# A change to a kernel

A Trainium2 kernel in raw Bass. Each change is traced through the code before it is run; then its result is given, and at the end why.

## The inputs

From the reference program:

~~~python
kernel_name = 'mk_macaron_d1_jaxref_r8_98bd3e'
~~~

The reference program's inputs, by name, type and shape:

~~~text
L0_attn_hidden_states: float32 [2, 1024, 512]
L0_attn_w_qkv: float32 [768, 512]
L0_attn_b_qkv: float32 [768]
L0_attn_w_dense: float32 [512, 512]
L0_attn_b_dense: float32 [512]
L0_ffn_w1: float32 [1792, 512]
L0_ffn_mean_w1: float32 [1792, 512]
L0_ffn_w2: float32 [512, 1792]
L0_ffn_mean_w2: float32 [512, 1792]
L0_ffn_w3: float32 [1792, 512]
L0_ffn_mean_w3: float32 [1792, 512]
~~~

## The kernel

This version passes the check below. Parts that the changes do not touch are left out, as marked.

~~~python
import numpy as np
import concourse.bass as bass
from concourse import mybir
F32 = mybir.dt.float32
F16 = mybir.dt.float16
BF16 = mybir.dt.bfloat16
I32 = mybir.dt.int32
I8 = mybir.dt.int8
ALU = mybir.AluOpType
ACT = mybir.ActivationFunctionType
AX = mybir.AxisListType
P = 128
BATCH, SEQ, HID, INTER = 2, 1024, 512, 1792
HEAD, KV_HEADS, Q_PER_KV = 16, 8, 4
TOKEN_TILES = BATCH * SEQ // P
SEQ_TILES = SEQ // P
HB = HID // P
# ... lines 18 to 21 left out
GROUPS = BATCH * KV_HEADS
QW = Q_PER_KV * HEAD
QC, KC = KV_HEADS * QW, KV_HEADS * HEAD
ROT = QC + KC
QKV = ROT + KC
ROWS = 3 * HEAD
MROWS = ROWS + 2
# ... lines 29 to 35 left out
BUF = 4
# ... lines 37 to 69 left out
PAIR_PIECES = [r for r, (kind, _) in enumerate(PIECES) if kind == "pair"]
NPAIR = len(PAIR_PIECES)
WIDE_TURNS = [
# ... lines 73 to 80 left out
SINGLE_TURNS = [
# ... lines 82 to 90 left out
TURN = turns(SINGLE_TURNS, [])
WIDE = turns(WIDE_TURNS, [("qk", 0, o) for o in range(3)])
# ... lines 93 to 96 left out
def build(nc, x_in, w1t, m1t, w3t, m3t, w2t, m2t, wqkvt, b_qkv, wdt, b_d, cos_in, sin_in, out):
    from contextlib import ExitStack
    RADD, RMAX = bass.bass_isa.ReduceOp.add, bass.bass_isa.ReduceOp.max
    ctx = ExitStack()
    base = 16512
    def at(name, shape, dt, offset):
        return nc.alloc_sbuf_tensor_at(name, shape, dt, offset=base + offset)
# ... lines 104 to 112 left out
    B0 = X0 + TOKEN_TILES * HID * 4
    C0 = B0 + 35840
    D0 = C0 + 35840
# ... lines 116 to 135 left out
    ident = at("ident", [P, P], F32, K0)
# ... lines 137 to 146 left out
    part = at("part", [P, 4, 2], F32, K0 + 2368)
    allr = at("allr", [P, 4, 2], F32, K0 + 2400)
    wc = at("wc", [P, 5, 6], F32, K0 + 3008)
    scal = at("scal", [P, 8], F32, K0 + 2528)
    rec = at("rec", [P, 4, Q_PER_KV], F32, K0 + 2560)
    rowmaxes = [at(f"rowmax{i}", [P, SEQ_TILES + SEQ_TILES // 2, 2, 2], F32, K0 + a) for i, a in enumerate((2624, 3712))]
    nm = at("nm", [P, 2, 2, 2, SEQ_TILES], F16, K0 + 2816)
# ... lines 154 to 157 left out
    wq = [at("wq_hi", [P, HB, QKV], F16, B0), at("wq_lo", [P, HB, QKV], F16, B0 + 6144)]
    wq_raw = at("wq_raw", [P, HB * QKV], F32, B0 + 12288)
    xt5 = [at("xt5_hi", [P, HB, CHUNK], F16, B0 + 12288), at("xt5_lo", [P, HB, CHUNK], F16, B0 + 16384)]
    xt6 = [at("xt6_hi", [P, HB, CHUNK], F16, B0 + 24576), at("xt6_lo", [P, HB, CHUNK], F16, B0 + 28672)]
    bq = at("bq", [P, QKV], F32, B0 + 32768)
    W0 = C0 + 8192
    R0 = B0 + 57344
    qkv_raw = [at(f"qkv_raw{i}", [P, QKV], F32, R0 + i * 3072) for i in range(2)]
    rot = [at(f"rot{i}", [P, ROT], F32, R0 + 6144 + i * 2560) for i in range(2)]
    rot_s = at("rot_s", [P, ROT], F32, R0 + 11264)
    v_all = at("v_all", [P, TOKEN_TILES, KV_HEADS, HEAD], F32, W0)
    vs = [at(f"vs{i}", [P, SEQ_TILES, 32], F32, W0 + 8192 + i * 1024) for i in range(BUF)]
    assert R0 + 13824 <= D0 and W0 + 12288 <= R0
    parts_q = at("parts_q", [P, TOKEN_TILES, KV_HEADS * Q_PER_KV, 64], F16, 0)
    parts_k = at("parts_k", [P, TOKEN_TILES, KV_HEADS, 64], F16, 65536)
    context = at("context", [P, SEQ_TILES, KV_HEADS // 2, BATCH, 2 * QW], F32, 0)
# ... lines 174 to 185 stand in the diff
    w1b, w3b, w2b = halves(w1b_all, 0, HB), halves(w32b_all, 0, HB), halves(w32b_all, 2 * W_T, IT)
    assert 57344 + 2 * W_T == X0
    ffn2 = working("b", 8192)
    xt1b = [at("xt1b_hi", [P, HB, CHUNK], F16, 0), at("xt1b_lo", [P, HB, CHUNK], F16, 4096)]
    ps = ctx.enter_context(nc.psum_tensor("ps", [P, 8, 512], F32))
    GATE, UP, DOWN, LNT = 0, 1, 2, 6
    PAIR_BANK, SINGLE_BANK, CTX_BANK = 4, 6, 7
    spill = nc.dram_tensor("spill", [P, 6 * W_T // 2], F16)
    def sem(name):
        return ctx.enter_context(nc.semaphore(name))
    x_loaded = [sem(f"x_loaded{i}") for i in range(CHUNKS)]
    w_loaded = [sem(f"w_loaded{i}") for i in range(15)]
    m_loaded = [sem(f"m_loaded{i}") for i in range(15)]
    tables_loaded, wq_loaded, wd_loaded = sem("tables_loaded"), sem("wq_loaded"), sem("wd_loaded")
    spilled, w1_back, w32_back = sem("spilled"), sem("w1_back"), sem("w32_back")
    consts_ready = sem("consts_ready")
    ones_ready = sem("ones_ready")
    diff_ready, diff2_ready = sem("diff_ready"), sem("diff2_ready")
    sign_ready, abs_ready = sem("sign_ready"), sem("abs_ready")
    bmax_ready = sem("bmax_ready")
    part_ready = sem("part_ready")
    allr_ready = sem("allr_ready")
    weff_ready = sem("weff_ready")
    whi_ready, wlo_ready = sem("whi_ready"), sem("wlo_ready")
    dve_chain = sem("dve_chain")
    pool_chain = sem("pool_chain")
    xnorm_ready = sem("xnorm_ready")
    lnt_full = sem("lnt_full")
    xhi_ready, xlo_ready = sem("xhi_ready"), sem("xlo_ready")
    gate_full, up_full, down_full = sem("gate_full"), sem("up_full"), sem("down_full")
    silu_ready, h_ready = sem("silu_ready"), sem("h_ready")
    hhi_ready, hlo_ready = sem("hhi_ready"), sem("hlo_ready")
    resid_ready = sem("resid_ready")
    out_stored = sem("out_stored")
    qkv_full, raw_ready = sem("qkv_full"), sem("raw_ready")
    turned_ready, rot_ready, sum_ready, v_ready = sem("turned_ready"), sem("rot_ready"), sem("sum_ready"), sem("v_ready")
    qkhi_ready, qklo_ready, kpad_ready = sem("qkhi_ready"), sem("qklo_ready"), sem("kpad_ready")
    vs_ready = sem("vs_ready")
    qkt_full = sem("qkt_full")
    pair_full, single_full = sem("pair_full"), sem("single_full")
    pair_taken, single_taken, wide_taken = sem("pair_taken"), sem("single_taken"), sem("wide_taken")
    max_step = sem("max_step")
# ... lines 228 to 235 stand in the diff
    def first_tile(t):
        return first_h[:, 2 * (t % 2):2 * (t % 2) + 2, 2 * P * (t // 2):2 * P * (t // 2 + 1)]
    def first_split(t, j):
        return first_hs[:, 2 * (t % 2) + j, 4 * P * (t // 2):4 * P * (t // 2 + 1)]
    def slice_of(w, t, p):
        if w < 2:
            return t.rearrange("p (a b) -> p a b", a=HB)[:, :, 2 * P * p:2 * P * (p + 1)]
# ... lines 243 to 245 left out
    def x_tiles_ready(eng, n):
        if n < 4:
            eng.wait_ge(x_loaded[n], 16)
        elif n < 8:
            eng.wait_ge(resid_ready, TPC * (n - 4) + TPC)
        else:
            eng.wait_ge(x2_ready, TPC * (n - 8) + TPC)
    def xt_of(n):
        return {5: xt5, 6: xt6, 7: xt1}.get(n) or (xt0 if n % 2 == 0 else (xt1b if n >= 8 else xt1))
    LN_AT = {4: 4, 8: 5, 12: 6}
    def taken(use):
# ... lines 257 to 262 stand in the diff
    def _(sp):
        x_rows = x_in.rearrange("(n p) h -> p n h", p=P)
        out_rows = out.rearrange("(n p) h -> p n h", p=P)
        def load_x(c):
            sp.dma_start(x[:, TPC * c:TPC * (c + 1), :], x_rows[:, TPC * c:TPC * (c + 1), :]).then_inc(x_loaded[c], 16)
        load_x(0)
        sources = [(w1t, m1t), (w3t, m3t), (w2t, m2t)]
        def load_piece(w, p, which):
# ... lines 271 to 274 left out
            sp.dma_start(to.rearrange("p (t n) -> p t n", t=per), src[:, per * p:per * (p + 1), :])\
# ... lines 276 to 281 left out
        sp.dma_start(cos[:, :, :], cs[0]).then_inc(tables_loaded, 16)
        sp.dma_start(sin[:, :, :], cs[1]).then_inc(tables_loaded, 16)
        for c in range(1, CHUNKS):
            sp.wait_ge(wlo_ready, 2 * SLICES + 2 * c)
            load_x(c)
        sp.wait_ge(whi_ready, 3 * SLICES)
        sp.wait_ge(wlo_ready, 3 * SLICES)
        sp.dma_start(spill.ap(), w_all[:, :]).then_inc(spilled, 16)
        sp.wait_ge(down_full, IT)
        sp.dma_start(wq_raw[:, :].rearrange("p (t n) -> p t n", t=HB), wqkvt.rearrange("(t p) n -> p t n", p=P))\
            .then_inc(wq_loaded, 16)
# ... lines 293 to 299 stand in the diff
            for n in range(4):
                i, b = divmod(n, 2)
                at_row = 64 * b + ROWS + i
# ... lines 303 to 308 stand in the diff
        sp.wait_ge(pv_full, NU * GROUPS)
        sp.wait_ge(single_taken, len(TURN))
        sp.dma_start(w32b_all[:, :], spill.ap()[:, W_T:3 * W_T]).then_inc(w32_back, 16)
        for c in range(CHUNKS):
            sp.wait_ge(resid_ready, TOKEN_TILES + TPC * (c + 1))
            sp.dma_start(out_rows[:, TPC * c:TPC * (c + 1), :], x[:, TPC * c:TPC * (c + 1), :]).then_inc(out_stored, 16)
        sp.wait_ge(out_stored, 16 * CHUNKS)
    @block.gpsimd
    def _(pool):
        steps = [0]
        def chain(ins):
            steps[0] += 1
            ins.then_inc(pool_chain, 1)
            pool.wait_ge(pool_chain, steps[0])
        chain(nc.gpsimd.memset(ident[:, :], 0.0))
        chain(nc.gpsimd.memset(ident16[:, :], 0.0))
        chain(nc.gpsimd.memset(negmask[:, :], 0.0))
        chain(nc.gpsimd.memset(shifted[:, :], 0.0))
        for m in (ident, ident16):
# ... lines 328 to 339 left out
        def down_difference(p):
# ... lines 341 to 344 left out
            nc.gpsimd.tensor_tensor(out=st, in0=st, in1=wbase[slot][:, p * cols:(p + 1) * cols],
                                    op=ALU.subtract).then_inc(diff2_ready, 1)
        def over_partitions(w):
            pool.wait_ge(part_ready, w + 1)
            nc.gpsimd.partition_all_reduce(allr[:, w, 0:1], part[:, w, 0:1], P, RADD).then_inc(allr_ready, 1)
            nc.gpsimd.partition_all_reduce(allr[:, w, 1:2], part[:, w, 1:2], P, RMAX).then_inc(allr_ready, 1)
# ... lines 351 to 358 left out
        H2 = HEAD // 2
        pool.wait_ge(tables_loaded, 48)
        pool.wait_ge(spilled, 16)
        s3 = rot_s[:, :].rearrange("p (h d) -> p h d", d=HEAD)
        for i in range(TOKEN_TILES):
            raw = qkv_raw[i % 2][:, 0:ROT].rearrange("p (h d) -> p h d", d=HEAD)
            pool.wait_ge(raw_ready, i + 1)
            if i:
                pool.wait_ge(sum_ready, i)
            for lo in (0, H2):
                table = sin[:, i % SEQ_TILES, lo:lo + H2].unsqueeze(1).to_broadcast([P, ROT // HEAD, H2])
                nc.gpsimd.tensor_tensor(out=s3[:, :, lo:lo + H2], in0=raw[:, :, H2 - lo:HEAD - lo], in1=table,
# ... lines 371 to 377 stand in the diff
            if g >= GROUPS:
                return
            b, kv = divmod(g, KV_HEADS)
            if g == 0:
                pool.wait_ge(ones_ready, 2 * BUF)
            pool.wait_ge(v_ready, SEQ_TILES * (b + 1))
            if g >= BUF:
                pool.wait_ge(pv_full, NU * (g - BUF + 1))
            nc.gpsimd.tensor_copy(vs[g % BUF][:, :, 0:HEAD], v_all[:, SEQ_TILES * b:SEQ_TILES * (b + 1), kv, :])\
                .then_inc(vs_ready, 1)
        def mask_unit(g, u):
            if not 0 <= g < GROUPS:
                return
            pool.wait_ge(wide_taken, drained(("scores", g, (u, 1))))
# ... lines 392 to 403 stand in the diff
            mask_unit(k - 1, 6)
    @block.scalar
    def _(act):
        dump = ps[:, DOWN:DOWN + 4, :].rearrange("p a b -> p (a b)")
        score_unit = act.alloc_register("score_unit")
        def magnitude(w, p):
            _, slot, first, n, cols = WEIGHTS[w]
# ... lines 411 to 424 left out
        def split_hi(w, p):
            _, slot, first, n, cols = WEIGHTS[w]
            act.wait_ge(weff_ready, SLICES * w + p + 1)
            nc.scalar.activation(half(w, 0, p), slice_of(w, wbase[slot][:, :], p), ACT.Copy,
                                 scale=wc[:, w, 3:4]).then_inc(whi_ready, 1)
        def ln_hi(n, j):
            act.wait_ge(lnt_full, TPC * n + j + 1)
            nc.scalar.copy(xt_of(n)[0][:, :, j * P:(j + 1) * P],
                           ps[:, LNT + j % 2, :].rearrange("p (a b) -> p a b", a=HB)).then_inc(xhi_ready, 1)
        def first_silu(t):
# ... lines 435 to 438 left out
            nc.scalar.activation(first_tile(t), ps[:, FIRST_BANKS[t % 4], :].rearrange("p (a b) -> p a b", a=2),
                                 ACT.Silu, scale=scal[:, 0:1]).then_inc(silu_ready, 1)
        def first_hi(t):
            act.wait_ge(h_ready, t + 1)
            act.wait_ge(wlo_ready, SLICES + t // 2 + 1)
            nc.scalar.copy(first_split(t, 0).rearrange("p (a b) -> p a b", a=2), first_tile(t)).then_inc(hhi_ready, 1)
# ... lines 445 to 495 left out
        def h_hi(T, u, bufs):
# ... lines 497 to 499 left out
            nc.scalar.copy(bufs["hs"][u][0][:, :], bufs["h"][u][:, :]).then_inc(hhi_ready, 1)
        def ffn(f, bufs):
            for c in range(1 - f, CHUNKS):
# ... lines 503 to 507 left out
                if f == 0 and c == 2:
                    act.wait_ge(dve_chain, WQ_READY)
                    nc.scalar.activation(wq[0][:, :, :].rearrange("p a b -> p (a b)"), wq_raw[:, :], ACT.Copy,
                                         scale=wc[:, 3, 3:4]).then_inc(whi_ready, 1)
# ... lines 512 to 537 left out
        def take_qk(g, o):
# ... lines 539 to 542 left out
            nc.scalar.copy(dst, wide(("qk", g, o))[:, 0, :].bitcast(F16)).then_inc(wide_taken, 1)
        def high_parts(i):
# ... lines 545 to 547 left out
            nc.scalar.copy(parts_q[:, i, :, 0:2 * HEAD].rearrange("p h (s d) -> p h s d", d=HEAD),
                           r[:, 0:nq, :].unsqueeze(2).to_broadcast([P, nq, 2, HEAD])).then_inc(qkhi_ready, 1)
            nc.scalar.copy(parts_k[:, i, :, 0:ROWS].rearrange("p h (s d) -> p h s d", d=HEAD)[:, :, 0:3:2, :],
                           r[:, nq:, :].unsqueeze(2).to_broadcast([P, KV_HEADS, 2, HEAD])).then_inc(qkhi_ready, 1)
# ... lines 552 to 564 left out
        def exps(g, u, pair):
# ... lines 566 to 572 left out
            nc.scalar.activation(probs[u % PBUF][:, 2 * pair:2 * pair + 2, 0:q1 - q0],
                                 wide(("scores", g, (u, pair)))[:, :, 0:q1 - q0], ACT.Exp, scale=score_unit)\
                .then_inc(wide_taken, 1)
        def take_rowmax(g):
# ... lines 577 to 581 left out
            nc.scalar.copy(mrow[:, :], wide(("rowmax", g, 0))[0:8 * SEQ_TILES, 0, :].bitcast(F16)[:, 0:P]).then_inc(wide_taken, 1)
        def take_context(g, c):
# ... lines 584 to 588 left out
            nc.scalar.copy(ctx_sb[:, :], ps[:, CTX_BANK, :]).then_inc(ctx_ready, 1)
        act.reg_load(score_unit, es[0:1, 0:1].bitcast(I32))
        for k in range(GROUPS + 2):
# ... lines 592 to 611 left out
            exps(k - 1, 2, 1)
            exps(k - 1, 3, 0)
            exps(k - 1, 3, 1)
            exps(k - 1, 4, 0)
            exps(k - 1, 4, 1)
            exps(k - 1, 5, 0)
            take_context(k - 1, 0)
# ... lines 619 to 632 stand in the diff
        ffn(1, ffn2)
    @block.vector
    def _(dve):
        steps = [0]
        def chain(ins):
            steps[0] += 1
            ins.then_inc(dve_chain, 1)
            dve.wait_ge(dve_chain, steps[0])
        def norm_stats(n):
# ... lines 642 to 652 left out
            chain(nc.vector.tensor_scalar(var, mean_var[:, m, :, 1], EPS, None, ALU.add))
# ... lines 654 to 661 left out
        def normalised(n):
# ... lines 663 to 665 left out
            for j in range(TPC):
                nc.vector.tensor_scalar(xnorm[j][:, :], x[:, TPC * m + j, :], mean_var[:, m, j, 0:1],
                                        rstd[:, m, j:j + 1], ALU.subtract, ALU.mult).then_inc(xnorm_ready, 1)
# ... lines 669 to 671 left out
        def ln_lo(n, j):
            dve.wait_ge(xhi_ready, TPC * n + j + 1)
            nc.vector.tensor_tensor(out=xt_of(n)[1][:, :, j * P:(j + 1) * P],
                                    in0=ps[:, LNT + j % 2, :].rearrange("p (a b) -> p a b", a=HB),
                                    in1=xt_of(n)[0][:, :, j * P:(j + 1) * P], op=ALU.subtract).then_inc(xlo_ready, 1)
        def base_max(w, p):
            _, slot, first, n, cols = WEIGHTS[w]
            dve.wait_ge(m_loaded[first + p], 16)
            nc.vector.tensor_reduce(bmax[:, first + p:first + p + 1], wbase[slot][:, p * cols:(p + 1) * cols],
                                    AX.X, ALU.max, apply_absolute_value=True).then_inc(bmax_ready, 1)
        def difference(w, p):
# ... lines 683 to 686 left out
            nc.vector.tensor_tensor(out=st, in0=st, in1=wbase[slot][:, p * cols:(p + 1) * cols],
                                    op=ALU.subtract).then_inc(diff_ready, 1)
        def power_of_two(w):
            bound, e, s, inv = (wc[:, w, i:i + 1] for i in (1, 2, 3, 4))
            tmp = wc[:, w, 5:6]
            chain(nc.vector.tensor_scalar(bound, bound, 2.0 ** -30, None, ALU.max))
            chain(nc.vector.tensor_scalar(e.bitcast(I32), bound.bitcast(I32), 23, None, ALU.logical_shift_right))
            chain(nc.vector.tensor_scalar(tmp.bitcast(I32), e.bitcast(I32), -1, 268, ALU.mult, ALU.add))
            chain(nc.vector.tensor_scalar(s.bitcast(I32), tmp.bitcast(I32), 23, None, ALU.logical_shift_left))
            chain(nc.vector.tensor_scalar(tmp.bitcast(I32), e.bitcast(I32), -14, None, ALU.add))
            chain(nc.vector.tensor_scalar(inv.bitcast(I32), tmp.bitcast(I32), 23, None, ALU.logical_shift_left))
        def weight_parts(w):
# ... lines 699 to 702 left out
            nc.vector.tensor_reduce(part[:, w, 1:2], bmax[:, first:first + n], AX.X, ALU.max).then_inc(part_ready, 1)
        def weight_stats(w):
            dve.wait_ge(allr_ready, 2 * (w + 1))
# ... lines 706 to 708 left out
        def effective(w, p):
# ... lines 710 to 713 left out
            nc.vector.scalar_tensor_tensor(out=b, in0=slice_of(w, wsign[:, :], p), scalar=wc[:, w, 0:1],
                                           in1=b, op0=ALU.mult, op1=ALU.add).then_inc(weff_ready, 1)
        def split_lo(w, p):
            _, slot, first, n, cols = WEIGHTS[w]
            dve.wait_ge(whi_ready, SLICES * w + p + 1)
            nc.vector.scalar_tensor_tensor(out=half(w, 1, p), in0=slice_of(w, wbase[slot][:, :], p),
                                           scalar=wc[:, w, 3:4], in1=half(w, 0, p), op0=ALU.mult,
                                           op1=ALU.subtract).then_inc(wlo_ready, 1)
        def first_product(t):
# ... lines 723 to 725 left out
            nc.vector.scalar_tensor_tensor(out=tile, in0=ps[:, FIRST_BANKS[t % 4], :].rearrange("p (a b) -> p a b", a=2),
                                           scalar=scal[:, 1:2], in1=tile, op0=ALU.mult, op1=ALU.mult).then_inc(h_ready, 1)
        def first_lo(t):
            dve.wait_ge(hhi_ready, t + 1)
            dve.wait_ge(h_ready, t + 1)
            nc.vector.tensor_tensor(out=first_split(t, 1).rearrange("p (a b) -> p a b", a=2), in0=first_tile(t),
                                    in1=first_split(t, 0).rearrange("p (a b) -> p a b", a=2),
                                    op=ALU.subtract).then_inc(hlo_ready, 1)
# ... lines 734 to 781 left out
        chain(nc.vector.tensor_tensor(out=scal[:, 2:3], in0=scal[:, 4:5], in1=wc[:, 2, 4:5], op=ALU.mult))
# ... lines 783 to 814 left out
        def ffn(f, bufs):
            for c in range(1 - f, CHUNKS):
# ... lines 817 to 842 left out
                if f == 0 and c == 1:
                    dve.wait_ge(wq_loaded, 16)
                    nc.vector.tensor_reduce(part[:, 3, 1:2], wq_raw[:, :], AX.X, ALU.max, apply_absolute_value=True)
                    nc.vector.memset(part[:, 3, 0:1], 0.0).then_inc(part_ready, 1)
                    dve.wait_ge(allr_ready, 8)
# ... lines 848 to 862 left out
                if f == 0 and c == 2:
                    dve.wait_ge(whi_ready, 3 * SLICES + 1)
                    nc.vector.scalar_tensor_tensor(
                        out=wq[1][:, :, :].rearrange("p a b -> p (a b)"), in0=wq_raw[:, :], scalar=wc[:, 3, 3:4],
                        in1=wq[0][:, :, :].rearrange("p a b -> p (a b)"), op0=ALU.mult,
                        op1=ALU.subtract).then_inc(wlo_ready, 1)
# ... lines 869 to 876 left out
        def add_bias(i):
# ... lines 878 to 882 left out
            nc.vector.scalar_tensor_tensor(
                out=qkv_raw[i % 2][:, :].rearrange("p (s n) -> p s n", s=2), in0=ps[:, b0:b0 + 2, 0:QKV // 2],
                scalar=scal[:, 3:4], in1=bq[:, :].rearrange("p (s n) -> p s n", s=2), op0=ALU.mult,
                op1=ALU.add).then_inc(raw_ready, 1)
        def along(i):
            dve.wait_ge(raw_ready, i + 1)
            factor = cos[:, i % SEQ_TILES, :].unsqueeze(1).to_broadcast([P, ROT // HEAD, HEAD])
            nc.vector.tensor_tensor(out=rot[i % 2][:, :].rearrange("p (h d) -> p h d", d=HEAD),
                                    in0=qkv_raw[i % 2][:, 0:ROT].rearrange("p (h d) -> p h d", d=HEAD), in1=factor,
                                    op=ALU.mult).then_inc(rot_ready, 1)
        def add_turned(i):
            dve.wait_ge(rot_ready, i + 1)
            dve.wait_ge(turned_ready, 2 * (i + 1))
            nc.vector.tensor_tensor(out=rot[i % 2][:, :], in0=rot[i % 2][:, :], in1=rot_s[:, :],
                                    op=ALU.add).then_inc(sum_ready, 1)
        def low_parts(i):
# ... lines 899 to 901 left out
            nc.vector.tensor_tensor(out=parts_q[:, i, :, 2 * HEAD:ROWS], in0=r[:, 0:nq, :],
                                    in1=parts_q[:, i, :, 0:HEAD], op=ALU.subtract).then_inc(qklo_ready, 1)
            nc.vector.tensor_tensor(out=parts_k[:, i, :, HEAD:2 * HEAD], in0=r[:, nq:, :],
                                    in1=parts_k[:, i, :, 0:HEAD], op=ALU.subtract).then_inc(qklo_ready, 1)
# ... lines 906 to 920 left out
        def reduce_piece(k, r):
# ... lines 922 to 927 left out
            if kind == "pair":
# ... lines 929 to 939 left out
                nc.vector.tensor_reduce(dst, src, AX.X, ALU.max).then_inc(pair_taken, 1)
                return
            dve.wait_ge(single_full, k * (NP_ - NPAIR) + [q for q in range(NP_) if q not in PAIR_PIECES].index(r) + 1)
            _, slot, j, _, w = parts[0]
            nc.vector.tensor_reduce(rowmax[:, slot, kind, j:j + 1], ps[:, SINGLE_BANK, 0:w], AX.X, ALU.max)\
                .then_inc(single_taken, 1)
        def split_rowmax(k):
            if k >= GROUPS:
                return
            dve.wait_ge(pair_taken, (k + 1) * NPAIR)
            dve.wait_ge(single_taken, taken(("piece", k, max(r for r in range(NP_) if r not in PAIR_PIECES))))
# ... lines 951 to 957 left out
            top = rowmax[:, 0:SEQ_TILES, :, :].rearrange("p t b j -> p (b j) t")
            hi, lo = (nm[:, i, :, :, :].rearrange("p b j t -> p (b j) t") for i in range(2))
            nc.vector.tensor_scalar(hi, top, -1.0 / M_UNIT, None, ALU.mult).then_inc(max_step, 1)
            dve.wait_ge(max_step, 2 * k + 2)
            nc.vector.scalar_tensor_tensor(out=lo, in0=top, scalar=-1.0 / M_UNIT, in1=hi, op0=ALU.mult,
                                           op1=ALU.subtract).then_inc(nm_ready, 1)
        def normalise(g, c):
            if not 0 <= g < GROUPS:
                return
            b, kv = divmod(g, KV_HEADS)
            dve.wait_ge(ctxt_full, g * 2 + c + 1)
            if c or g:
                dve.wait_ge(single_taken, taken(("ctx", g, 0) if c else ("ctx", g - 1, 1)))
            t = ps[:, SINGLE_BANK, :].rearrange("p (t h d) -> p t h d", t=4, h=Q_PER_KV)
            nc.vector.reciprocal(rec[:, :, :], t[:, :, :, HEAD]).then_inc(rec_ready, 1)
            dve.wait_ge(rec_ready, g * 2 + c + 1)
            at_col = QW * (kv % 2)
            dst = context[:, 4 * c:4 * c + 4, kv // 2, b, at_col:at_col + QW].rearrange("p t (h d) -> p t h d", d=HEAD)
# ... lines 976 to 982 stand in the diff
            reduce_piece(k, 3)
            reduce_piece(k, 4)
            reduce_piece(k, 5)
            reduce_piece(k, 6)
            reduce_piece(k, 7)
            reduce_piece(k, 8)
            reduce_piece(k, 9)
# ... lines 990 to 992 left out
            normalise(k - 2, 0)
# ... lines 994 to 998 left out
            reduce_piece(k, 18)
            reduce_piece(k, 19)
            reduce_piece(k, 20)
            reduce_piece(k, 21)
            normalise(k - 2, 1)
            reduce_piece(k, 22)
# ... lines 1005 to 1020 stand in the diff
                ln_lo(8, 2 * (i - 12))
                ln_lo(8, 2 * (i - 12) + 1)
        ffn(1, ffn2)
    @block.tensor
    def _(pe):
        mm, tr = nc.tensor.matmul, nc.tensor.transpose
        PASSES = ((0, 0), (0, 1), (1, 0))
        def ln_transpose(n, j):
# ... lines 1029 to 1032 left out
            for h in range(HB):
                last = tr(ps[:, LNT + j % 2, h * P:(h + 1) * P], xnorm[j][:, h * P:(h + 1) * P], ident[:, :])
            last.then_inc(lnt_full, 1)
        def up_product(bank, w, xt, t, full):
            for k in range(HB):
                for n, (a, b) in enumerate(PASSES):
                    last = mm(ps[:, bank, :], w[a][:, k, bass.ts(t, P)], xt[b][:, k, :],
                              start=(k == 0 and n == 0), stop=(k == HB - 1 and n == 2))
            last.then_inc(full, 1)
# ... lines 1042 to 1049 left out
        def down(T, t, u, w, bufs, first, last_tile):
# ... lines 1051 to 1053 left out
            for j in range(TPC):
                for n, (a, b) in enumerate(PASSES):
                    last = mm(ps[:, DOWN + j, :], hs[a][:, j * P:(j + 1) * P], w[b][:, t, :],
                              start=(first and n == 0), stop=(last_tile and n == 2))
            last.then_inc(down_full, 1)
        def first_chunk():
# ... lines 1060 to 1074 left out
            for t in range(IT):
# ... lines 1076 to 1078 left out
                for j in range(TPC):
                    for n, (a, b) in enumerate(PASSES):
                        last = mm(ps[:, DOWN + j, :], first_split(t, a)[:, j * P:(j + 1) * P], w2s[b][:, t, :],
                                  start=(t == 0 and n == 0), stop=(t == IT - 1 and n == 2))
                last.then_inc(down_full, 1)
# ... lines 1084 to 1139 left out
        def single_free(use):
            if TURN[use]:
                pe.wait_ge(single_taken, TURN[use])
        def wide_free(use):
            if WIDE[use] > 1:
                pe.wait_ge(wide_taken, WIDE[use] - 1)
        def transpose_qk(g, o):
# ... lines 1147 to 1149 left out
            if o == 0:
                pe.wait_ge(qkhi_ready, 2 * SEQ_TILES * (b + 1))
                pe.wait_ge(qklo_ready, 2 * SEQ_TILES * (b + 1))
# ... lines 1153 to 1155 left out
            for tt in range(SEQ_TILES):
                if o < 2:
                    h = Q_PER_KV * kv + 2 * o
                    src = parts_q[:, SEQ_TILES * b + tt, h:h + 2, :].rearrange("p h c -> p (h c)")
                    last = tr(bank[:, tt * P:(tt + 1) * P], src, ident16[:, :])
                else:
                    for at_row in (0, 64):
                        last = tr(bank[at_row:at_row + 64, tt * P:(tt + 1) * P], parts_k[:, SEQ_TILES * b + tt, kv, :],
                                  ident16[:, :])
            last.then_inc(qkt_full, 1)
        def qkv(i):
# ... lines 1167 to 1173 left out
            if i == 1:
                pe.wait_ge(resid_ready, TOKEN_TILES)
# ... lines 1176 to 1180 left out
            for s in range(2):
                for k in range(HB):
                    for n, (a, b) in enumerate(PASSES):
                        last = mm(ps[:, 2 * (i % 2) + s, 0:QKV // 2], xt[a][:, k, j * P:(j + 1) * P],
                                  wq[b][:, k, s * QKV // 2:(s + 1) * QKV // 2],
                                  start=(k == 0 and n == 0), stop=(k == HB - 1 and n == 2))
            last.then_inc(qkv_full, 1)
# ... lines 1188 to 1201 left out
        def score_piece(k, r):
# ... lines 1203 to 1206 left out
            if r == 0:
                pe.wait_ge(wide_taken, drained(("qk", k, 2)))
            if kind == "pair":
                n = k * NPAIR + PAIR_PIECES.index(r)
                if n:
                    pe.wait_ge(pair_taken, n)
                off = 0
                for qt, slot, j, k0, w in parts:
                    for b in (0, 1):
                        last = partial(PAIR_BANK + b, off, b, v, qt, j, k0, w)
                    off += w
                    if k0 + w == P * (qt + 1):
                        for b in (0, 1):
                            lower(PAIR_BANK + b, off - P, b)
                        for b in (0, 1):
                            last = upper(PAIR_BANK + b, off - P, b)
                last.then_inc(pair_full, 1)
# ... lines 1224 to 1226 left out
            for qt, slot, j, k0, w in parts:
                last = partial(SINGLE_BANK, off, kind, v, qt, j, k0, w)
                if k0 + w == P * (qt + 1):
                    lower(SINGLE_BANK, off + w - P, kind)
                    last = upper(SINGLE_BANK, off + w - P, kind)
                off += w
            last.then_inc(single_full, 1)
        def transpose_rowmax(g):
            if not 0 <= g < GROUPS:
                return
            pe.wait_ge(nm_ready, g + 1)
            wide_free(("rowmax", g, 0))
            bank = wide(("rowmax", g, 0))[0:8 * SEQ_TILES, 0, :].bitcast(F16)
            tr(bank[:, 0:P], nm[:, :, :, :, :].rearrange("p i b j t -> p (i b j t)"), ident16[:, :])\
                .then_inc(mt_full, 1)
        def scores_t(g, u, pair):
            if not 0 <= g < GROUPS:
                return
            q0, q1, _ = unit_cols(u)
            kt = UNITS[u][1]
            v = g % BUF
            if u == 0 and pair == 0:
                pe.wait_ge(m_placed, 64 * g + 64)
            wide_free(("scores", g, (u, pair)))
            bank = wide(("scores", g, (u, pair)))
            for b in (0, 1):
                last = mm(bank[:, b, 0:q1 - q0], ka[v][64 * b:64 * b + MROWS, kt * P:(kt + 1) * P],
                          qa[v][64 * b:64 * b + MROWS, pair, q0:q1], start=True, stop=True)
            last.then_inc(st_full, 1)
        def values(g, u):
            if not 0 <= g < GROUPS:
                return
            c, kt = UNITS[u]
            q0, q1, at = unit_cols(u)
            pe.wait_ge(wide_taken, drained(("scores", g, (u, 1))))
            if u in DIAGONAL:
                pe.wait_ge(diag_ready, g * ND + DIAGONAL.index(u) + 1)
            if u == 0:
                pe.wait_ge(vs_ready, g + 1)
            first = u in (0, 4)
            if first and (c or g):
                pe.wait_ge(ctx_ready, g * 2 + c)
            for h in range(Q_PER_KV):
                last = mm(ps[32 * h:32 * h + 32, CTX_BANK, at:512], vs[g % BUF][:, kt, :],
                          probs[u % PBUF][:, h, 0:q1 - q0], start=first, stop=u in (3, NU - 1))
            last.then_inc(pv_full, 1)
        def transpose_context(g, c):
            if not 0 <= g < GROUPS:
                return
            pe.wait_ge(ctx_ready, g * 2 + c + 1)
            single_free(("ctx", g, c))
            for j in range(4):
                last = tr(ps[:, SINGLE_BANK, j * P:(j + 1) * P], ctx_sb[:, j * P:(j + 1) * P], ident[:, :])
            last.then_inc(ctxt_full, 1)
# ... lines 1281 to 1287 stand in the diff
            score_piece(k, 0)
            scores_t(k - 2, 8, 0)
            score_piece(k, 1)
            transpose_qk(k + 1, 0)
            score_piece(k, 2)
            scores_t(k - 2, 8, 1)
            values(k - 2, 6)
            score_piece(k, 3)
            transpose_rowmax(k - 1)
            scores_t(k - 2, 9, 0)
            score_piece(k, 4)
            scores_t(k - 2, 9, 1)
            values(k - 2, 7)
            score_piece(k, 5)
            scores_t(k - 2, 10, 0)
            values(k - 2, 8)
            score_piece(k, 6)
            scores_t(k - 2, 10, 1)
            values(k - 2, 9)
            score_piece(k, 7)
            scores_t(k - 2, 11, 0)
# ... lines 1309 to 1329 left out
            scores_t(k - 1, 2, 1)
            score_piece(k, 17)
            score_piece(k, 18)
            scores_t(k - 1, 3, 0)
            values(k - 1, 1)
            scores_t(k - 1, 3, 1)
            scores_t(k - 1, 4, 0)
            score_piece(k, 19)
            values(k - 1, 2)
            scores_t(k - 1, 4, 1)
            score_piece(k, 20)
            scores_t(k - 1, 5, 0)
            score_piece(k, 21)
            values(k - 1, 3)
            transpose_context(k - 2, 1)
            scores_t(k - 1, 5, 1)
            score_piece(k, 22)
            scores_t(k - 1, 6, 0)
            score_piece(k, 23)
            values(k - 1, 4)
            score_piece(k, 24)
# ... lines 1351 to 1381 stand in the diff
        ffn(1, ffn2, w1b, w3b, w2b)
    ctx.close()
SLICES = IT // 2
LN_STEPS = 4 + 4 + 3 + 12 + 1
WEIGHT_STEPS = 2 + 6
SCAL_READY = LN_STEPS + WEIGHT_STEPS + 2
WQ_READY = SCAL_READY + 2 * WEIGHT_STEPS + 2 + 2 * LN_STEPS + 1 + 6 + 1
def rotation_tables():
    inv = (1.0 / np.float32(1000000.0) ** (np.arange(0, HEAD, 2, dtype=np.float32) / np.float32(HEAD))).astype(np.float32)
# ... lines 1391 to 1393 left out
def kernel(**inputs):
# ... lines 1395 to 1398 left out
    def by_kind(a):
        a = a.reshape(a.shape[:-1] + (KV_HEADS, QKV // KV_HEADS))
        cut = [a[..., lo:hi].reshape(a.shape[:-2] + (-1,)) for lo, hi in ((0, QW), (QW, QW + HEAD), (QW + HEAD, QW + 2 * HEAD))]
# ... lines 1402 to 1416 left out
~~~

## The check

Each version is built for the chip and then run in the instruction-level simulator with its race detector on. The run must end, and the outputs must be finite and agree with the reference within bounds. A version can fail by a data race, a semaphore race, a deadlock, NaN or inf, wrong values, a read of memory that it has not written, or a refusal by the build. The simulator fills memory that was never written with NaN and refuses most reads of bytes that still belong to an earlier tile.

## Change 1, to the kernel above

~~~diff
--- before.py
+++ after.py
@@ -174,12 +174,15 @@
     QA_AT = (D0, D0 + 8192, B0 + 24576, C0)
     qa = [at(f"qa{i}", [P, 2, SEQ], F16, a) for i, a in enumerate(QA_AT)]
     ka = [at(f"ka{i}", [P, SEQ], F16, a + 4096) for i, a in enumerate(QA_AT)]
-    mrow = at("mrow", [8 * SEQ_TILES, P], F16, C0 + 6144)
+    mrow = at("mrow", [8 * SEQ_TILES, P], F16, B0 + 34816)
     probs = [at(f"probs{i}", [P, Q_PER_KV, 512], F32, B0 + i * 8192) for i in range(PBUF)]
     ctx_sb = at("ctx_sb", [P, 512], F32, B0 + 32768)
-    wd = at("wd", [P, HB, HID], F32, R0)
+    wd_raw = at("wd_raw", [P, HB, HID], F32, R0)
+    wd_at = [at(f"wd_at{i}", [P, 2, HID], F16, a) for i, a in enumerate((D0 + 6144, D0 + 14336, B0 + 30720, C0 + 6144))]
+    wd = [at(f"wd_{n}", [P, HB, HID], F16, R0 + 4096 * i) for i, n in enumerate(("hi", "lo"))]
     bd = at("bd", [P, HID], F32, R0 + 8192)
-    ctx_t = [at(f"ctx_t{i}", [P, HB, P], F32, R0 + 10240 + i * 2048) for i in range(2)]
+    ctx_t = [[at(f"ctx_t{n}{i}", [P, HB, P], F16, R0 + 10240 + i * 2048 + j * 1024) for j, n in enumerate(("hi", "lo"))]
+             for i in range(2)]
     assert R0 + 14336 == D0
     w1b_all = at("w1b_all", [P, W_T], F16, 57344)
     w32b_all = at("w32b_all", [P, 2 * W_T], F16, B0)
@@ -228,8 +231,9 @@
     nm_ready, mt_full, m_placed = sem("nm_ready"), sem("mt_full"), sem("m_placed")
     st_full, diag_ready, pv_full = sem("st_full"), sem("diag_ready"), sem("pv_full")
     ctx_ready, ctxt_full, rec_ready = sem("ctx_ready"), sem("ctxt_full"), sem("rec_ready")
-    dt_full, ctx_t_ready, dense_full, bias_ready, x2_ready = (
-        sem("dt_full"), sem("ctx_t_ready"), sem("dense_full"), sem("bias_ready"), sem("x2_ready"))
+    dt_full, ctx_hi_ready, ctx_lo_ready, dense_full, bias_ready, x2_ready = (
+        sem("dt_full"), sem("ctx_hi_ready"), sem("ctx_lo_ready"), sem("dense_full"), sem("bias_ready"), sem("x2_ready"))
+    wd_scaled, wdhi_ready, wdlo_ready, wd_placed = sem("wd_scaled"), sem("wdhi_ready"), sem("wdlo_ready"), sem("wd_placed")
     block = ctx.enter_context(nc.Block())
     WEIGHTS = [(w1s, 0, 0, 4, INTER), (w3s, 1, 4, 4, INTER), (w2s, 2, 8, 7, 2 * HID)]
     FIRST_BANKS = (GATE, UP, LNT, LNT + 1)
@@ -257,6 +261,10 @@
         return TURN[use] + 1
     def drained(use):
         return WIDE[use] + 1
+    def rows_bank(i):
+        return PAIR_BANK if i < SEQ_TILES else PAIR_BANK + i % 2
+    def dense_bank(i):
+        return PAIR_BANK + 1 if i < SEQ_TILES else i % 2
     def wide(use):
         return ps[:, 2 * (WIDE[use] % 2):2 * (WIDE[use] % 2) + 2, :]
     @block.sync
@@ -293,7 +301,7 @@
         sp.dma_start(bq[:, :], b_qkv.partition_broadcast(P)).then_inc(tables_loaded, 16)
         sp.wait_ge(qklo_ready, 2 * TOKEN_TILES)
         sp.wait_ge(v_ready, TOKEN_TILES)
-        sp.dma_start(wd[:, :, :], wdt.rearrange("(t p) n -> p t n", p=P)).then_inc(wd_loaded, 16)
+        sp.dma_start(wd_raw[:, :, :], wdt.rearrange("(t p) n -> p t n", p=P)).then_inc(wd_loaded, 16)
         sp.dma_start(bd[:, :], b_d.partition_broadcast(P)).then_inc(wd_loaded, 16)
         for g in range(GROUPS):
             sp.wait_ge(wide_taken, drained(("rowmax", g, 0)))
@@ -303,6 +311,11 @@
                 sp.dma_start(qa[g % BUF][at_row:at_row + 1, :, :].rearrange("r j (t q) -> r (j t) q", q=P),
                              mrow[2 * SEQ_TILES * n:2 * SEQ_TILES * (n + 1), :])\
                     .then_inc(m_placed, 16)
+            if g == 2:
+                sp.wait_ge(wdlo_ready, HB)
+                for i in range(2):
+                    for n in range(2):
+                        sp.dma_start(wd[i][:, 2 * n:2 * n + 2, :], wd_at[2 * i + n][:, :, :]).then_inc(wd_placed, 16)
         sp.wait_ge(spilled, 16)
         sp.wait_ge(wide_taken, drained(("qk", GROUPS - 1, 2)))
         sp.dma_start(w1b_all[:, :], spill.ap()[:, 0:W_T]).then_inc(w1_back, 16)
@@ -371,7 +384,9 @@
                                         op=ALU.mult).then_inc(turned_ready, 1)
             if i < BUF:
                 nc.gpsimd.memset(vs[i][:, :, HEAD + 1:32], 0.0).then_inc(ones_ready, 1)
-                nc.gpsimd.memset(vs[i][:, :, HEAD:HEAD + 1], 1.0).then_inc(ones_ready, 1)
+                chain(nc.gpsimd.memset(vs[i][:, :, HEAD:HEAD + 1], 1.0))
+                nc.gpsimd.tensor_scalar(vs[i][:, :, HEAD:HEAD + 1], vs[i][:, :, HEAD:HEAD + 1], wc[:, 4, 4:5], None,
+                                        ALU.mult).then_inc(ones_ready, 1)
             if i % 2 == 0 and i < 8:
                 nc.gpsimd.memset(parts_k[:, 4 * (i // 2):4 * (i // 2) + 4, :, ROWS:MROWS], M_UNIT).then_inc(kpad_ready, 1)
         def copy_v(g):
@@ -392,12 +407,29 @@
             p = probs[u % PBUF][:, :, 0:P]
             nc.gpsimd.affine_select(out=p, in_=p, compare_op=ALU.is_ge, fill=0.0, base=0,
                                     pattern=[[0, Q_PER_KV], [1, P]], channel_multiplier=-1).then_inc(diag_ready, 1)
+        def dense_high(n):
+            if n == 0:
+                pool.wait_ge(wd_scaled, 1)
+            chain(nc.gpsimd.tensor_scalar(wd_raw[:, n, :], wd_raw[:, n, :], wc[:, 3, 3:4], None, ALU.mult))
+            nc.gpsimd.tensor_copy(wd_at[n // 2][:, n % 2, :], wd_raw[:, n, :]).then_inc(wdhi_ready, 1)
+        def dense_low(n):
+            pool.wait_ge(wdhi_ready, n + 1)
+            nc.gpsimd.tensor_tensor(out=wd_at[2 + n // 2][:, n % 2, :], in0=wd_raw[:, n, :], in1=wd_at[n // 2][:, n % 2, :],
+                                    op=ALU.subtract).then_inc(wdlo_ready, 1)
+        pool.wait_ge(part_ready, 5)
+        nc.gpsimd.partition_all_reduce(allr[:, 3, 1:2], part[:, 3, 1:2], P, RMAX).then_inc(allr_ready, 1)
         for k in range(GROUPS + 2):
             mask_unit(k - 2, 7)
             mask_unit(k - 2, 8)
             mask_unit(k - 1, 0)
             mask_unit(k - 1, 1)
             copy_v(k)
+            if k == 1:
+                for n in range(HB):
+                    dense_high(n)
+            if k == 2:
+                for n in range(HB):
+                    dense_low(n)
             mask_unit(k - 1, 2)
             mask_unit(k - 1, 3)
             mask_unit(k - 1, 5)
@@ -619,14 +651,13 @@
             exps(k - 1, 5, 1)
             exps(k - 1, 6, 0)
             exps(k - 1, 6, 1)
-        def take_ctx_t(i):
+        def context_high(i):
             act.wait_ge(dt_full, i + 1)
-            if i >= 2:
-                act.wait_ge(dense_full, i - 1)
-            nc.scalar.copy(ctx_t[i % 2][:, :, :].rearrange("p a b -> p (a b)"), ps[:, 4 + i % 2, :])\
-                .then_inc(ctx_t_ready, 1)
-        for i in range(TOKEN_TILES):
-            take_ctx_t(i)
+            act.wait_ge(dense_full, i - 1)
+            nc.scalar.copy(ctx_t[i % 2][0][:, :, :].rearrange("p a b -> p (a b)"), ps[:, rows_bank(i), :])\
+                .then_inc(ctx_hi_ready, 1)
+        for i in range(SEQ_TILES, TOKEN_TILES):
+            context_high(i)
             if i in (12, 13):
                 ln_hi(8, 2 * (i - 12))
                 ln_hi(8, 2 * (i - 12) + 1)
@@ -976,7 +1007,18 @@
             nc.vector.tensor_tensor(out=dst, in0=t[:, :, :, 0:HEAD],
                                     in1=rec[:, :, :].unsqueeze(3).to_broadcast([P, 4, Q_PER_KV, HEAD]),
                                     op=ALU.mult).then_inc(single_taken, 1)
-        for k in range(GROUPS + 2):
+        def dense_bound():
+            dve.wait_ge(wd_loaded, 32)
+            nc.vector.tensor_reduce(part[:, 3, 1:2], wd_raw[:, :, :].rearrange("p t n -> p (t n)"), AX.X, ALU.max,
+                                    apply_absolute_value=True)\
+                .then_inc(part_ready, 1)
+        def dense_scale():
+            dve.wait_ge(allr_ready, 9)
+            chain(nc.vector.tensor_copy(wc[:, 3, 1:2], allr[:, 3, 1:2]))
+            power_of_two(3)
+            chain(nc.vector.tensor_tensor(out=scal[:, 4:5], in0=wc[:, 3, 4:5], in1=wc[:, 4, 4:5], op=ALU.mult))
+            nc.vector.tensor_copy(wc[:, 3, 1:2], allr[:, 3, 1:2]).then_inc(wd_scaled, 1)
+        for k in range(GROUPS):
             reduce_piece(k, 0)
             reduce_piece(k, 1)
             reduce_piece(k, 2)
@@ -1005,16 +1047,76 @@
             reduce_piece(k, 23)
             reduce_piece(k, 24)
             split_rowmax(k)
-        dve.wait_ge(wd_loaded, 32)
+            if k == 0:
+                dense_bound()
+            if k == 1:
+                dense_scale()
         def bias_x(i):
             nc.vector.tensor_tensor(out=x[:, i, :], in0=x[:, i, :], in1=bd[:, :], op=ALU.add).then_inc(bias_ready, 1)
-        bias_x(0)
-        for i in range(TOKEN_TILES):
-            if i + 1 < TOKEN_TILES:
-                bias_x(i + 1)
+        def context_high(i):
+            dve.wait_ge(dt_full, i + 1)
+            if i >= 2:
+                dve.wait_ge(dense_full, i - 1)
+            nc.vector.tensor_copy(ctx_t[i % 2][0][:, :, :].rearrange("p a b -> p (a b)"), ps[:, rows_bank(i), :])\
+                .then_inc(ctx_hi_ready, 1)
+        def context_low(i):
+            dve.wait_ge(ctx_hi_ready, i + 1)
+            hi, lo = (t[:, :, :].rearrange("p a b -> p (a b)") for t in ctx_t[i % 2])
+            nc.vector.tensor_tensor(out=lo, in0=ps[:, rows_bank(i), :], in1=hi, op=ALU.subtract).then_inc(ctx_lo_ready, 1)
+        def add_dense(i):
             dve.wait_ge(dense_full, i + 1)
             dve.wait_ge(bias_ready, i + 1)
-            nc.vector.tensor_tensor(out=x[:, i, :], in0=ps[:, i % 2, :], in1=x[:, i, :], op=ALU.add).then_inc(x2_ready, 1)
+            nc.vector.scalar_tensor_tensor(out=x[:, i, :], in0=ps[:, dense_bank(i), :], scalar=scal[:, 4:5], in1=x[:, i, :],
+                                           op0=ALU.mult, op1=ALU.add).then_inc(x2_ready, 1)
+        context_high(0)
+        context_low(0)
+        bias_x(0)
+        bias_x(1)
+        context_high(1)
+        context_low(1)
+        bias_x(2)
+        bias_x(3)
+        add_dense(0)
+        context_high(2)
+        context_low(2)
+        bias_x(4)
+        bias_x(5)
+        add_dense(1)
+        context_high(3)
+        context_low(3)
+        bias_x(6)
+        bias_x(7)
+        normalise(14, 0)
+        add_dense(2)
+        context_high(4)
+        context_low(4)
+        bias_x(8)
+        bias_x(9)
+        add_dense(3)
+        normalise(14, 1)
+        context_high(5)
+        context_low(5)
+        bias_x(10)
+        bias_x(11)
+        add_dense(4)
+        normalise(15, 0)
+        context_high(6)
+        context_low(6)
+        bias_x(12)
+        bias_x(13)
+        add_dense(5)
+        context_high(7)
+        context_low(7)
+        bias_x(14)
+        bias_x(15)
+        add_dense(6)
+        normalise(15, 1)
+        add_dense(7)
+        context_low(SEQ_TILES)
+        for i in range(SEQ_TILES, TOKEN_TILES):
+            if i + 1 < TOKEN_TILES:
+                context_low(i + 1)
+            add_dense(i)
             if i == 8:
                 layer_norm(8)
             if i in (12, 13):
@@ -1281,7 +1383,7 @@
         pe.wait_ge(raw_ready, TOKEN_TILES)
         for o in range(3):
             transpose_qk(0, o)
-        for k in range(GROUPS + 2):
+        for k in range(GROUPS):
             scores_t(k - 2, 7, 0)
             values(k - 2, 5)
             scores_t(k - 2, 7, 1)
@@ -1351,31 +1453,144 @@
             scores_t(k - 1, 6, 1)
         def transpose_rows(i):
             b, tt = divmod(i, SEQ_TILES)
-            if i >= 2:
-                pe.wait_ge(ctx_t_ready, i - 1)
+            if tt % 4 == 0:
+                pe.wait_ge(single_taken, taken(("ctx", GROUPS * (b + 1) // BATCH - 1, tt // 4)))
+            if i == 0:
+                pe.wait_ge(pair_taken, NPAIR * GROUPS)
+            elif i <= SEQ_TILES:
+                pe.wait_ge(ctx_lo_ready, i)
+            elif i == SEQ_TILES + 1:
+                pe.wait_ge(x2_ready, SEQ_TILES)
+            else:
+                pe.wait_ge(ctx_lo_ready, i - 1)
             for q in range(HB):
-                last = tr(ps[:, 4 + i % 2, q * P:(q + 1) * P], context[:, tt, q, b, :], ident[:, :])
+                last = tr(ps[:, rows_bank(i), q * P:(q + 1) * P], context[:, tt, q, b, :], ident[:, :])
             last.then_inc(dt_full, 1)
-        def project(i):
-            pe.wait_ge(ctx_t_ready, i + 1)
-            if i >= 2:
-                pe.wait_ge(x2_ready, i - 1)
-            for q in range(HB):
-                last = mm(ps[:, i % 2, :], ctx_t[i % 2][:, q, :], wd[:, q, :], start=(q == 0), stop=(q == HB - 1))
-            last.then_inc(dense_full, 1)
-        pe.wait_ge(single_taken, len(TURN))
-        pe.wait_ge(pair_taken, NPAIR * GROUPS)
-        pe.wait_ge(wd_loaded, 32)
-        pe.wait_ge(wide_taken, len(WIDE))
-        pe.wait_ge(ctx_ready, 2 * GROUPS)
+        def project(i, q):
+            if i == 0 and q == 0:
+                pe.wait_ge(wd_placed, 64)
+            if q == 0:
+                pe.wait_ge(ctx_hi_ready, i + 1)
+                pe.wait_ge(ctx_lo_ready, i + 1)
+                if 0 < i < SEQ_TILES:
+                    pe.wait_ge(x2_ready, i)
+                elif i in (SEQ_TILES, SEQ_TILES + 1):
+                    pe.wait_ge(wide_taken, len(WIDE))
+                elif i:
+                    pe.wait_ge(x2_ready, i - 1)
+            for n, (a, b) in enumerate(PASSES):
+                last = mm(ps[:, dense_bank(i), :], ctx_t[i % 2][a][:, q, :], wd[b][:, q, :], start=(q == 0 and n == 0),
+                          stop=(q == HB - 1 and n == 2))
+            if q == HB - 1:
+                last.then_inc(dense_full, 1)
+        scores_t(14, 7, 0)
         transpose_rows(0)
-        for i in range(TOKEN_TILES):
+        project(0, 0)
+        values(14, 5)
+        scores_t(14, 7, 1)
+        project(0, 1)
+        scores_t(14, 8, 0)
+        transpose_rows(1)
+        scores_t(14, 8, 1)
+        project(0, 2)
+        values(14, 6)
+        transpose_rowmax(15)
+        scores_t(14, 9, 0)
+        project(0, 3)
+        scores_t(14, 9, 1)
+        project(1, 0)
+        values(14, 7)
+        scores_t(14, 10, 0)
+        project(1, 1)
+        values(14, 8)
+        scores_t(14, 10, 1)
+        transpose_rows(2)
+        values(14, 9)
+        scores_t(14, 11, 0)
+        project(1, 2)
+        scores_t(14, 11, 1)
+        project(1, 3)
+        values(14, 10)
+        scores_t(15, 0, 0)
+        project(2, 0)
+        scores_t(15, 0, 1)
+        project(2, 1)
+        values(14, 11)
+        scores_t(15, 1, 0)
+        transpose_rows(3)
+        transpose_context(14, 0)
+        scores_t(15, 1, 1)
+        project(2, 2)
+        values(15, 0)
+        scores_t(15, 2, 0)
+        project(2, 3)
+        scores_t(15, 2, 1)
+        project(3, 0)
+        scores_t(15, 3, 0)
+        project(3, 1)
+        values(15, 1)
+        scores_t(15, 3, 1)
+        transpose_rows(4)
+        scores_t(15, 4, 0)
+        project(3, 2)
+        values(15, 2)
+        scores_t(15, 4, 1)
+        project(3, 3)
+        scores_t(15, 5, 0)
+        project(4, 0)
+        values(15, 3)
+        transpose_context(14, 1)
+        scores_t(15, 5, 1)
+        project(4, 1)
+        scores_t(15, 6, 0)
+        transpose_rows(5)
+        values(15, 4)
+        scores_t(15, 6, 1)
+        project(4, 2)
+        scores_t(15, 7, 0)
+        project(4, 3)
+        transpose_context(15, 0)
+        values(15, 5)
+        scores_t(15, 7, 1)
+        project(5, 0)
+        scores_t(15, 8, 0)
+        project(5, 1)
+        scores_t(15, 8, 1)
+        transpose_rows(6)
+        values(15, 6)
+        scores_t(15, 9, 0)
+        project(5, 2)
+        scores_t(15, 9, 1)
+        project(5, 3)
+        values(15, 7)
+        scores_t(15, 10, 0)
+        project(6, 0)
+        values(15, 8)
+        scores_t(15, 10, 1)
+        project(6, 1)
+        values(15, 9)
+        scores_t(15, 11, 0)
+        transpose_rows(7)
+        scores_t(15, 11, 1)
+        project(6, 2)
+        values(15, 10)
+        values(15, 11)
+        transpose_rows(8)
+        project(6, 3)
+        project(7, 0)
+        transpose_context(15, 1)
+        project(7, 1)
+        project(7, 2)
+        project(7, 3)
+        for i in range(SEQ_TILES, TOKEN_TILES):
             if i + 1 < TOKEN_TILES:
                 transpose_rows(i + 1)
             if i in (12, 13):
+                pe.wait_ge(ctx_ready, 2 * GROUPS)
                 ln_transpose(8, 2 * (i - 12))
                 ln_transpose(8, 2 * (i - 12) + 1)
-            project(i)
+            for q in range(HB):
+                project(i, q)
         pe.wait_ge(x2_ready, TOKEN_TILES)
         pe.wait_ge(w1_back, 16)
         pe.wait_ge(w32_back, 16)
~~~

### Trace

1. Hunks in order.
- H1: `mrow` moves to B0+34816; `wd` becomes `wd_raw` (F32, R0), four `wd_at` (F16) and `wd` hi/lo (F16, R0); `ctx_t` becomes F16 hi/lo.
- H2: semaphores `ctx_hi_ready`, `ctx_lo_ready`, `wd_scaled`, `wdhi_ready`, `wdlo_ready`, `wd_placed`.
- H3: `rows_bank`, `dense_bank`.
- H4: load into `wd_raw`.
- H5: SP at g == 2 waits `wdlo_ready` ≥ 4, four DMAs `wd_at` → `wd`.
- H6: ones column of `vs` multiplied by `wc[:, 4, 4:5]`.
- H7: Pool `dense_high`, `dense_low`, wait on `part_ready` ≥ 5, a ninth all-reduce.
- H8: ACT `context_high` for i = 8..15.
- H9: DVE `dense_bound`, `dense_scale`; loop shortened to GROUPS.
- H10: DVE tail.
- H11, H12: PE loop shortened, tail interleaved with `project(i, q)`.

2. Layout. `mrow` takes 256 B from B0+34816 to B0+35072, after `ctx_sb` (ends B0+34816) and below C0 = B0+35840; `bq` (ends B0+35840) was there. Its last reader `add_bias(15)` comes before DVE's `nm_ready` increments, which lead through `mt_full` to `take_rowmax`. `wd_at` are 2048 B each at QA_AT+6144, behind `ka` (4096 to 6144). `wd_at[2]` spans B0+30720 to B0+32768 and ends where `ctx_sb` starts; D0+14336 ends at D0+16384, and what lies in D0 is left out. `ctx_t` ends at R0+10240+2048+1024+1024 = R0+14336 = D0. The printed ranges are disjoint.

3. Can the new semaphore chain complete? Pool, before its k loop: `pool.wait_ge(part_ready, 5)`. `part_ready` gets three increments from `weight_parts`, one from the `wq` statistics, and the fifth from `dense_bound()`, which DVE issues under `if k == 0` after all of `reduce_piece(0, 0..24)` and `split_rowmax(0)`. Those need PE's iteration k = 0: `score_piece(0, r)` and `transpose_qk(1, o)`; `values(-2, ·)` and `values(-1, ·)` return at once. `values` is the only printed PE function that waits on Pool (`vs_ready`, `diag_ready`). `wd_loaded` ≥ 32 follows `qklo_ready` and `v_ready`, both before the attention loop. So `part_ready` reaches 5 and `allr_ready` reaches 9.

4. Pool, k = 0: `copy_v(0)` only. k = 1: `mask_unit(-1, ·)` return, `mask_unit(0, 0)`, `mask_unit(0, 1)`, `copy_v(1)`, then `dense_high(0)` with `pool.wait_ge(wd_scaled, 1)`. Only after the four `dense_high` come `mask_unit(0, 2)`, `(0, 3)`, `(0, 5)`, `(0, 6)`.

5. Who raises `wd_scaled`? Only `dense_scale()`, under `if k == 1`, after `reduce_piece(1, 24)` and `split_rowmax(1)`. `reduce_piece(1, 19)` to `(1, 24)` wait on `single_full` or the pair count for those pieces, raised by `score_piece(1, r)` on PE.

6. PE, k = 1, printed order: `score_piece(1, 19)`, `values(0, 2)`, `scores_t(0, 4, 1)`, `score_piece(1, 20)`, …, `values(0, 3)`, …, `score_piece(1, 22)`, `(1, 23)`, `values(0, 4)`, `score_piece(1, 24)`. `values` has `if u in DIAGONAL: pe.wait_ge(diag_ready, g * ND + DIAGONAL.index(u) + 1)`. The definition of DIAGONAL is left out, but Pool's calls name the masked units: 0, 1, 2, 3, 5, 6, 7, 8, one `diag_ready` increment each, and `mask_unit` has no other filter. `probs` unit 2 is masked by `affine_select`, so `values(0, 2)` needs `diag_ready` ≥ 3.

7. Count: when Pool stops at `wd_scaled`, `diag_ready` is 2 (units 0 and 1 of group 0). The third increment is `mask_unit(0, 2)`, behind the wait. PE stops at `values(0, 2)`, before `score_piece(1, 20)`. DVE stops at `reduce_piece(1, 20)` at the latest, before `dense_scale()`. The cycle is Pool waits `wd_scaled` → DVE waits piece (1, 20) → PE waits `diag_ready` ≥ 3 → Pool. `values(0, 3)`, also ahead of `score_piece(1, 22)`, closes the same cycle. Each wait blocks its own queue, so the cycle holds on every schedule.

8. Is something met earlier? H6 reads `wc[:, 4, 4:5]` on Pool in trips i = 0..3. `wc` has shape [P, 5, 6], so index 4 is in bounds. The writer of `wc[:, 4, ·]` is left out. Before the read Pool has passed `pool.wait_ge(raw_ready, i + 1)`, raised by DVE's `add_bias(i)`, so a chained DVE write before the QKV phase is ordered. The read of `vs` follows its memset through `chain`. `ones_ready` still gets 2 per trip, 8 = 2·BUF. Operands are SBUF, legal for Pool.

9. `dense_bound` overwrites `part[:, 3, 1:2]`; the earlier reader, Pool's all-reduce for w = 3, is closed by `dve.wait_ge(allr_ready, 8)`. Pool's rewrite of `allr[:, 3, 1:2]` follows `part_ready` ≥ 5, after DVE's use of it in the first FFN. `wd_raw` is read behind `dve.wait_ge(wd_loaded, 32)`, the full count of both DMAs. The load overwrites `qkv_raw` and `rot` behind the unchanged waits on `qklo_ready` and `v_ready`.

10. `dense_scale` is never reached. It would overwrite `wc[:, 3, ·]` and `scal[:, 4:5]`, whose earlier uses lie before the chained steps; its extra `dve_chain` steps come after `WQ_READY` and leave that count alone.

11. Beyond the cycle: SP at g == 2 waits `wdlo_ready` ≥ 4, raised in Pool's k = 2 after `mask_unit(1, 1)` and `copy_v(2)`; it is also never met. The DMAs write `wd` over `wd_raw` after the last `dense_low`, whose increments cover its reads. `wd_placed` ≥ 64 is the full count of four DMAs. In the tail, `transpose_rows(1)` reuses bank 4 behind `ctx_lo_ready` ≥ 1, and `project(i, 0)` reuses bank 5 behind `x2_ready` ≥ i. For i = 9, bank 5 waits `x2_ready` ≥ 8. ACT's `context_high(8)` and DVE's `context_low(8)` on bank 4 are separated by `ctx_hi_ready` ≥ 9.

12. Build. Six semaphores are added and one removed. The DMAs of H5 are F16 to F16, so SP may issue them. The new matmuls take F16 operands into one bank of 512 fp32 columns; DVE's `context_low` and `add_dense` each have one PSUM input.

13. Weighing. The cycle of steps 4 to 7 is certain on every schedule and arrives in attention iteration k = 1, before any tail code. The only earlier risk is the read of `wc[:, 4, 4:5]`, whose writer is not printed; the printed lines show no fault there. The forecast is a deadlock at `pool.wait_ge(wd_scaled, 1)`.

Verdict before the run: it deadlocks (chance of passing: 4 in 100).

### Result

The version deadlocked.

~~~text
DeadlockException: Deadlock detected!
simulate(): machine quiescent with 57 timeline(s) still parked — deadlock:
  core 0 I-1360: parked on SemWait { wait: SyncWait { sync_type: semaphore, id: 187, ant_name: Some("st_full"), wait_mode: sem_ge_imm, wait_value: Some(10), wait_reg: None }, receive_overhead_ns: 4 }
  core 0 I-212: parked on SemWait { wait: SyncWait { sync_type: semaphore, id: 182, ant_name: Some("wide_taken"), wait_mode: sem_ge_imm, wait_value: Some(30), wait_reg: None }, receive_overhead_ns: 0 }
  core 0 I-4293: parked on SemWait { wait: SyncWait { sync_type: semaphore, id: 179, ant_name: Some("single_full"), wait_mode: sem_ge_imm, wait_value: Some(23), wait_reg: None }, receive_overhead_ns: 7 }
  core 0 I-469: parked on SemWait { wait: SyncWait { sync_type: semaphore, id: 199, ant_name: Some("wd_scaled"), wait_mode: sem_ge_imm, wait_value: Some(1), wait_reg: None }, receive_overhead_ns: 35 }
[cut]
~~~

## Trying a fix

Steps 4 to 7 found this cycle. I-469 is parked on `wd_scaled` ≥ 1, I-4293 on `single_full` ≥ 23, and I-1360 on `st_full` ≥ 10, the scores behind `values(0, 2)`. The printed message is cut. The repair here is to release group 0's masks before Pool waits for `dense_scale()`.

~~~diff
--- before.py
+++ after.py
@@ -425,8 +425,8 @@
             mask_unit(k - 1, 1)
             copy_v(k)
-            if k == 1:
+            if k == 2:
                 for n in range(HB):
                     dense_high(n)
-            if k == 2:
+            if k == 3:
                 for n in range(HB):
                     dense_low(n)
~~~

Pool now issues all masks of its k = 1 before the wait, so PE can finish group 1's pieces and DVE can raise `wd_scaled`. SP's wait at g == 2 follows the placement of that group's rows, so Pool can reach k = 3 and `wdlo_ready` can reach 4. All counts stay the same. The remaining risk is a fault in left-out lines or in the tail, which the deadlock kept from running. Chance of passing: 85 in 100.

The patched version passed the check.

The run confirms that the cycle is gone and that no second fault stood behind it in the simulator; the patched version was not run on a chip. The patch cures the fault and keeps the fp16 split. It gives up the early start of `dense_high`, and SP's wait at `g == 2` may now hold back group 3's `m_placed` DMAs until Pool's trip 3. Calling both helpers at `k == 2` also looks possible, but was not run.

## Why change 1 failed

The rule is that a wait inside a pipelined loop must not stand ahead of work that the awaited increment itself needs. It follows from the program order of the three queues. Before the change Pool's loop had no wait on `wd_scaled`, and `wd` was loaded in fp32 and used as it was, so no mask waited for DVE to work out the scale of `wd`. A chip would hang too: the Trainium skill's "Debugging Trainium Hangs" names an unsatisfiable set of semaphore waits as a cause of hangs.

The trace in hindsight. Step 7 decided it by closing the cycle from steps 4 to 6. Step 6 inferred the left-out `DIAGONAL` from Pool's `mask_unit` calls. Step 7's "`reduce_piece(1, 20)` at the latest" holds for a single piece by the printed wait on `single_full`; for a pair piece the wait is in left-out lines. Step 3's count of five `part_ready` increments rested partly on left-out lines, and Pool's arrival at `wd_scaled` confirms it. Step 2's "The printed ranges are disjoint" is false as written: `wd` lies on `wd_raw` at R0, and `wd_at[2]` lies on the end of `xt6_lo`. The order of their uses has to keep them apart, not their addresses. Step 2 left the contents of D0 open, and step 8 left the writer of `wc[:, 4, 4:5]` open. The patched version keeps those lines and passes, so the checker has no objection to them. The trace named no second fault.

To carry over. When a new wait goes into the middle of one engine's pipelined loop, find the trip in which its increment is issued. Then check whether the producer's earlier waits need increments that the waiting engine issues only after the new wait.
